# A change to a kernel

A Trainium2 kernel in raw Bass. Each change is traced through the code before it is run; then its result is given, and at the end why.

## The inputs

From the reference program:

~~~python
kernel_name = 'mk_flamingo_gated_d1_seqx_r8_52c833'
~~~

The reference program's inputs, by name, type and shape:

~~~text
x: float32 [64, 64, 256]
ctx_512: float32 [64, 64, 64]
g_xattn: float32 [1]
g_ffn: float32 [1]
L0_xattn_Wq: float32 [256, 256]
L0_xattn_Wkv_expand: float32 [512, 64]
L0_xattn_Wout: float32 [256, 256]
L0_ffn_W_up: float32 [1024, 256]
L0_ffn_b_up: float32 [1024]
L0_ffn_W_down: float32 [128, 1024]
L0_ffn_b_down: float32 [128]
L0_ffn_W_q: float32 [1024, 128]
L0_ffn_keys: float32 [8, 45, 2, 64]
L0_ffn_down_embed: float32 [2048, 128]
L0_ffn_up_embed: float32 [2048, 256]
~~~

## The kernel

This version passes the check below. Parts that the changes do not touch are left out, as marked.

~~~python
import concourse.bass as bass
from concourse import mybir
from contextlib import ExitStack
TOKENS, DM, CTX = 4096, 256, 64
SEQ, HEADS, HD = 64, 16, 16
DUP, DP = 1024, 128
RH, NK, K8 = 8, 45, 8
SLOTS = RH * K8
NE, R = 2048, 128
C = NE // R
TILE = 128
TILES = TOKENS // TILE
Q = TILE // 2
EPS = 1e-5
MASKED = -1e30
def flamingo_layer(nc, x, ctx_512, g_xattn, g_ffn, Wq, Wkv, Wout, W_up, b_up, W_down, b_down, W_r,
                   keys, down_embed, up_embed, out):
    F, H, U = mybir.dt.float32, mybir.dt.bfloat16, mybir.dt.uint32
    ALU, ACT, AX = mybir.AluOpType, mybir.ActivationFunctionType, mybir.AxisListType
    x_d = x.rearrange("b s d -> (b s) d").rearrange("(t p) d -> t p d", p=TILE)
    ctx_d = ctx_512.rearrange("b s d -> (b s) d").rearrange("(t p) d -> t p d", p=TILE)
    out_d = out.rearrange("b s d -> (b s) d").rearrange("(t p) d -> t p d", p=TILE)
    rows_d = nc.dram_tensor("expert_rows", (2, Q, 2, SLOTS), H, kind="Internal").ap()
    es = ExitStack()
    with es:
        def sb(name, shape, dt=F):
            return es.enter_context(nc.sbuf_tensor(name, shape, dt))
        def sem(name):
            return es.enter_context(nc.semaphore(name))
        ident = sb("ident", [128, 128])
        ident_h = sb("ident_h", [128, 128], H)
        causal = sb("causal", [128, 8, SEQ], H)
        head_of = sb("head_of", [128, 8])
        col_iota = sb("col_iota", [128, C], H)
        a_iota = sb("a_iota", [128, K8, 2 * SLOTS], H)
        p_iota = sb("p_iota", [128, 1])
        minus_half = sb("minus_half", [128, 1])
        gates = sb("gates", [128, 2])
        bup_sb = sb("bup_sb", [128, DUP // 128])
# ... lines 40 to 57 left out
        rstdb = sb("rstdb", [128, 1])
        xn1 = sb("xn1", [128, DM])
        xn = sb("xn", [128, DM])
        xnT = sb("xnT", [128, 2, TILE])
        ctxT = sb("ctxT", [CTX, 2, 2, SEQ])
        qT = sb("qT", [128, 2, TILE])
        k_diag = sb("k_diag", [128, 2, 2, 8, SEQ])
        v_diag = sb("v_diag", [128, 2, 8, 2, HD + 1])
        smax = sb("smax", [128, HEADS])
        P = sb("P", [128, HEADS, SEQ])
        PT = sb("PT", [128, 8, TILE])
        rsum = sb("rsum", [128, 8, 2, 1])
        oT = sb("oT", [128, 2, TILE])
        x1 = sb("x1", [128, 2, DM])
        xn2T = sb("xn2T", [128, 2, TILE])
        up_pre = P[:, :, :].rearrange("p h k -> p (h k)").rearrange("p (a t) -> p a t", a=8)
        up_t = PT
        up_act = PT
        hT = sb("hT", [DP, TILE])
        sims = sb("sims", [128, 2, 2 * RH, NK])
        z = sb("z", [R, 2, TILE, C])
        zl = sb("zl", [R, 2, TILE, C])
        zll = sb("zll", [R, 2, TILE, C], H)
        x1k = sb("x1k", [128, 2, DM])
        top = sb("top", [128, 2 * RH, K8])
# ... lines 83 to 114 left out
        banks = [es.enter_context(nc.psum_tensor(f"bank{i}", [128, 512], F)) for i in range(8)]
        bT, bD, bG0, bG1, bS0, bS1, bP0, bP1 = banks
        bG, bS, bP = (bG0, bG1), (bS0, bS1), (bP0, bP1)
        wq_n = P[:, 0:8, :].rearrange("p h k -> p (h k)").rearrange("p (a k) -> p a k", a=2)
        wo_n = P[:, 8:16, :].rearrange("p h k -> p (h k)").rearrange("p (a k) -> p a k", a=2)
        wkv_n = PT[:, 0:2, :].rearrange("p a b -> p (a b)").rearrange("p (a k) -> p a k", a=4)
        z_flat = [z[:, n, :, :].rearrange("p t c -> p (t c)") for n in range(2)]
        zl_flat = [zl[:, n, :, :].rearrange("p t c -> p (t c)") for n in range(2)]
# ... lines 123 to 126 left out
        de_n = zl_flat[0].rearrange("p (c d) -> p c d", c=C)
        keysT = z_flat[1][:, 1024:2048].rearrange("p (h n) -> p h n", h=8)[:, :, 0:NK]
        S = {n: sem(n) for n in (
            "wq_in wkvo_in wup_in wdn_in router_in de_in ue_in small_in "
            "const_step ident_ok consts gate_done wT_pe wT_dve wT_act simw_pe simw_done "
            "x_in0 x_in1 ctx_in0 ctx_in1 stats stats2 eps_ok rstd_ok xn_ok xT_pe xT_sb ctxT_sb q_pe v_pe q_sb v_sb0 v_sb1 "
            "kdiag s_pe0 s_pe1 max0 max1 exp0 exp1 pt_pe0 pt_pe1 pt_sb0 pt_sb1 av_pe rs_ok o_ok "
            "oT_pe oT_sb wo_pe x1_ok lstats lstats2 leps_ok lrstd_ok xn2_ok x2T_pe x2T_sb "
            "up_pe0 up_pe1 pre0 pre1 tanh0 tanh1 act0 act1 hid_pe hid_sb sim_pe0 sim_pe1 sim_sb0 sim_sb1 "
            "z_pe0 z_pe1 z_pe2 z_pe3 z_sb0 z_sb1 z_sb2 z_sb3 "
            "zl_ok zll_ok x1k_ok top_v top_i rep_ok sums_ok best_v best_i b_ok ab_ok eq_ok pick_ok tree4 tree2 xy_ok "
            "e_ok rci_ok rh_ok rdup_ok dif_ok ex_ok exs_ok exr_ok p_ok sm_pe sm_ok rows_out "
            "rows_in0 rows_in1 hotrT0 hotrT1 hotr_in0 hotr_in1 hotc g_pe0 g_pe1 g_pe2 g_pe3 gm0 gm1 gm2 gm3 zs0 zs1 zs2 zs3 zp_ok zt_ok u_ok uh1 uh2 uh3 ul_ok "
            "uc0 uc1 uc2 w_pe0 w_pe1 w_pe2 w_pe3 w_sb0 w_sb1 w_sb2 w_sb3 out_pe y_ok y_out0 y_out1 settled"
        ).split()}
        class Tile:
            def __init__(self, eng, t, count, pair):
                self.eng, self.t, self.pair, self.count = eng, t, pair, count
                self.later = not isinstance(t, int)
            def wait(self, name):
                self.eng.wait_ge(S[name], self.count(1))
            def wait_apart(self, name):
                self.wait(name)
                self.eng.sem_inc(S["settled"], 1)
            def wait_dma(self, name, n=1):
                self.eng.wait_ge(S[name], 16 * n * self.count(1))
            def wait_dma_side(self, name):
                self.eng.wait_ge(S[name], 16 * (self.pair + 1))
            def free(self, name, n=1):
                if self.later or self.t > 0:
                    self.eng.wait_ge(S[name], n * self.count(0))
            def free_apart(self, name, n=1):
                if self.later or self.t > 0:
                    self.eng.wait_ge(S[name], n * self.count(0))
                    self.eng.sem_inc(S["settled"], 1)
            def free2(self, name, apart=False):
                if self.later or self.t > 1:
                    self.eng.wait_ge(S[name], self.count(-1))
                    if apart:
                        self.eng.sem_inc(S["settled"], 1)
            def free_dma_side(self, name):
                if self.later or self.pair > 0:
                    self.eng.wait_ge(S[name], 16 * self.pair)
        DEPTH = 5
        def one_turn(eng, turn, i):
            tiles = [Tile(eng, i - d, lambda k, t=i - d: t + k, (i - d) // 2) if 0 <= i - d < TILES else None
                     for d in range(DEPTH)]
            turn(*tiles, (i - 1) % 2)
        def start(eng, turn, i):
            one_turn(eng, turn, i)
        def pipeline(eng, turn):
            def at(i):
                one_turn(eng, turn, i)
# ... lines 180 to 189 left out
        def top_half(ap):
            return ap.bitcast(H)[:, :, 1::2]
# ... lines 192 to 209 left out
        ATTENTION, OTHERS = range(0, 3), range(3, len(list(weight_groups())))
# ... lines 211 to 225 left out
        def _(sp):
            def turn(L, A, Fw, B, Ct, side):
# ... lines 228 to 239 left out
                if B:
                    B.wait_apart("rh_ok")
                    for half in range(2):
                        sp.dma_start(rows_d[side, :, half, :], r_h[half * Q:half * Q + Q, :]).then_inc(S["rows_out"], 16)
                    B.wait_dma("rows_out", 2)
                    sp.sem_inc(S["settled"], 1)
# ... lines 246 to 259 left out
            sp.dma_start(wkv_n, Wkv.rearrange("(a p) k -> p a k", p=128)).then_inc(S["wkvo_in"], 16)
            sp.dma_start(bup_sb[:, :], b_up.rearrange("(a p) -> p a", p=128), allow_slow_non_contiguous=True).then_inc(S["small_in"], 16)
            sp.dma_start(bdn_sb[:, :], b_down.rearrange("(p a) -> p a", a=1)).then_inc(S["small_in"], 16)
            sp.dma_start(gates[:, 0:1], g_xattn.rearrange("(a b) -> a b", b=1).to_broadcast([128, 1])).then_inc(S["small_in"], 16)
# ... lines 264 to 279 left out
        def _(pool):
            def turn(L, A, Fw, B, Ct, side):
                if B:
                    B.wait("z_sb3")
                    B.free2("g_pe3")
                    if Ct:
                        Ct.wait("uc2")
                    nc.gpsimd.tensor_tensor(zl[:, side, :, :], z[:, side, :, :], top_half(z[:, side, :, :]), ALU.subtract).then_inc(S["zl_ok"], 1)
                if B:
                    B.wait("zl_ok")
                    nc.gpsimd.tensor_tensor(zll[:, side, :, :], zl[:, side, :, :], top_half(zl[:, side, :, :]), ALU.subtract).then_inc(S["zll_ok"], 1)
                if A:
                    A.wait("leps_ok")
                    nc.gpsimd.tensor_tensor(rstdb[:, :], vepsb[:, :], minus_half[:, :], ALU.pow).then_inc(S["lrstd_ok"], 1)
                if L:
                    L.wait("eps_ok")
                    nc.gpsimd.tensor_tensor(rstd[:, :], veps[:, :], minus_half[:, :], ALU.pow).then_inc(S["rstd_ok"], 1)
            steps = [0]
            def step(ins):
                ins.then_inc(S["const_step"], 1)
                steps[0] += 1
                pool.wait_ge(S["const_step"], steps[0])
            small = dict(allow_small_or_imprecise_dtypes=True)
            step(nc.gpsimd.memset(ident[:, :], 0.0))
            step(nc.gpsimd.memset(minus_half[:, :], -0.5))
            nc.gpsimd.affine_select(out=ident[:, :], in_=ident[:, :], compare_op=ALU.not_equal, fill=1.0,
                                    base=0, pattern=[[-1, 128]], channel_multiplier=1).then_inc(S["ident_ok"], 1)
            start(pool, turn, 0)
            step(nc.gpsimd.memset(causal[:, :, :], 0.0))
            step(nc.gpsimd.memset(head_of[:, :], 1.0))
            step(nc.gpsimd.memset(v_diag[:, :, :, :, :], 0.0))
            for s in range(2):
                rows = causal[s * SEQ:s * SEQ + SEQ, :, :]
                step(nc.gpsimd.affine_select(out=rows, in_=rows, compare_op=ALU.is_ge, fill=MASKED,
                                             base=0, pattern=[[0, 8], [-1, SEQ]], channel_multiplier=1))
            for odd in range(2):
                step(nc.gpsimd.memset(v_diag[odd * 64:odd * 64 + 64, :, :, odd, HD:HD + 1], 1.0))
            step(nc.gpsimd.affine_select(out=head_of[:, :], in_=head_of[:, :], compare_op=ALU.is_ge, fill=0.0,
                                         base=0, pattern=[[-HD, 8]], channel_multiplier=1))
            step(nc.gpsimd.affine_select(out=head_of[:, :], in_=head_of[:, :], compare_op=ALU.is_ge, fill=0.0,
                                         base=HD - 1, pattern=[[HD, 8]], channel_multiplier=-1))
            pool.wait_ge(S["ident_ok"], 1)
            nc.gpsimd.tensor_copy(ident_h[:, :], ident[:, :]).then_inc(S["consts"], 1)
            start(pool, turn, 1)
            step(nc.gpsimd.memset(uc[:, :, :, :], 0.0))
            step(nc.gpsimd.iota(col_iota[:, :], pattern=[[1, C]], base=0, channel_multiplier=0, **small))
            step(nc.gpsimd.iota(a_iota[:, :, :], pattern=[[1, K8], [0, 2 * SLOTS]], base=0, channel_multiplier=0, **small))
            nc.gpsimd.iota(p_iota[:, :], pattern=[[0, 1]], base=0, channel_multiplier=1, **small).then_inc(S["consts"], 1)
            pool.wait_ge(S["simw_done"], 1)
            pipeline(pool, turn)
        @block.scalar
        def _(act):
            def turn(L, A, Fw, B, Ct, side):
                def copy(dst, src, done, scale=1.0):
                    nc.scalar.activation(dst, src, ACT.Copy, scale=scale).then_inc(S[done], 1)
                def up_bias(n):
                    Fw.wait(f"up_pe{n}")
                    Fw.wait("pt_pe1")
                    Fw.wait("av_pe")
                    for m in range(4):
                        c = 4 * n + m
                        last = nc.scalar.activation(up_pre[:, c, :], bS[n][:, 128 * m:128 * m + 128], ACT.Identity,
                                                    bias=bup_sb[:, c:c + 1])
                    last.then_inc(S[f"pre{n}"], 1)
                def up_tanh(n):
                    Fw.wait(f"pre{n}")
                    nc.scalar.activation(up_t[:, 4 * n:4 * n + 4, :], up_pre[:, 4 * n:4 * n + 4, :], ACT.Tanh,
                                         scale=0.5).then_inc(S[f"tanh{n}"], 1)
                def values(odd):
                    rows = slice(odd * 64, odd * 64 + 64)
                    A.wait("v_pe")
                    A.free("av_pe")
                    copy(v_diag[rows, :, :, odd, 0:HD],
                         bP0[rows, :].rearrange("k (b h o d) -> k b h o d", b=2, h=8, o=2)[:, :, :, odd, :], f"v_sb{odd}")
                def similarities(s):
                    Fw.free2("top_i")
                    Fw.wait(f"sim_pe{s}")
                    copy(sims[:, 1 - side, RH * s:RH * s + RH, :], bP[s][:, 0:RH * NK].rearrange("t (h k) -> t h k", h=RH), f"sim_sb{s}")
                def exps(half):
                    A.wait(f"max{half}")
                    if Fw:
                        Fw.wait("act1")
                    for h in range(8 * half, 8 * half + 8):
                        last = nc.scalar.activation(P[:, h, :], bS[half][:, SEQ * (h % 8):SEQ * (h % 8) + SEQ], ACT.Exp,
                                                    bias=smax[:, h:h + 1])
                    last.then_inc(S[f"exp{half}"], 1)
                def probs_T(n):
                    A.wait(f"pt_pe{n}")
                    if Fw:
                        Fw.wait("hid_pe")
                    copy(PT[:, 4 * n:4 * n + 4, :], bP[n][:, :].rearrange("p (a t) -> p a t", a=4), f"pt_sb{n}")
                def coef_copy(k):
                    Ct.wait(f"w_pe{k}")
                    if k == 0:
                        Ct.free("out_pe")
                    copy(coef[:, :, :, 16 * k:16 * k + 16], bG[k % 2][:, :].rearrange("r (q h c) -> r c h q", q=16, h=2), f"w_sb{k}")
                def z_copy(n):
                    if n == 0:
                        Fw.free2("g_pe3")
                        Fw.free2("zll_ok")
                    Fw.wait(f"z_pe{n}")
                    copy(z[:, 1 - side, :, 4 * n:4 * n + 4], bS[n % 2][:, :].rearrange("r (c t) -> r t c", c=4), f"z_sb{n}")
                if A:
                    A.wait("xT_pe")
                    A.free("q_pe")
                    copy(xnT[:, :, :], bT[:, 0:256].rearrange("p (a t) -> p a t", a=2), "xT_sb")
                    A.wait("xT_pe")
                    A.free("v_pe")
                    copy(ctxT[:, :, :, :], bT[0:CTX, 256:384].rearrange("l (b k) -> l b k", b=2)
                         .unsqueeze(2).to_broadcast([CTX, 2, 2, SEQ]), "ctxT_sb")
                if Fw:
                    up_bias(0)
                    up_tanh(0)
                if A:
                    A.wait("q_pe")
                    A.free("s_pe1")
                    copy(qT[:, :, :], bD[:, 0:256].rearrange("p (a t) -> p a t", a=2), "q_sb")
                    A.wait("q_pe")
                    A.free("s_pe1")
                    for h in range(8):
                        last = nc.scalar.activation(k_diag[:, :, :, h, :], bD[:, 256:512].rearrange("p (a b k) -> p a b k", a=2, b=2),
                                                    ACT.Copy, scale=head_of[:, h:h + 1])
                    last.then_inc(S["kdiag"], 1)
                    values(0)
                if Fw:
                    up_bias(1)
                if B:
                    B.wait("x1_ok")
                    B.free_dma_side(f"y_out{side}")
                    copy(x1k[:, side, :], x1[:, side, :], "x1k_ok")
                if Fw:
                    up_tanh(1)
                if A:
                    values(1)
                    exps(0)
                if Fw:
                    Fw.wait("hid_pe")
                    Fw.free("z_pe3")
                    nc.scalar.activation(hT[:, :], bD[:, 0:TILE], ACT.Identity, bias=bdn_sb[:, 0:1]).then_inc(S["hid_sb"], 1)
                if Ct:
                    Ct.wait("zp_ok")
                    nc.scalar.activation(zt[:, :], zp[:, :], ACT.Tanh, scale=0.5).then_inc(S["zt_ok"], 1)
                if Fw:
                    similarities(0)
                if A:
                    exps(1)
                if Fw:
                    similarities(1)
                    z_copy(0)
                if A:
                    probs_T(0)
                    probs_T(1)
                if Fw:
                    z_copy(1)
                if Ct:
                    coef_copy(0)
                    coef_copy(1)
                    coef_copy(2)
                if A:
                    A.wait("oT_pe")
                    A.free("wo_pe")
                    copy(oT[:, :, :], bT[:, 0:256].rearrange("p (a t) -> p a t", a=2), "oT_sb")
                if Ct:
                    coef_copy(3)
                if Fw:
                    z_copy(2)
                    z_copy(3)
                if B:
                    B.wait("top_i")
                    B.free("pick_ok")
                    copy(top_rep[:, :, :, :], topi[:, :, :].rearrange("p l a -> p a l").unsqueeze(3).to_broadcast([128, K8, 2 * RH, K8]), "rep_ok")
                    B.wait("dif_ok")
                    B.free("p_ok")
                    nc.scalar.activation(ex[:, :, :], dif[:, :, :], ACT.Exp).then_inc(S["ex_ok"], 1)
                if A:
                    A.wait("x2T_pe")
                    A.free("up_pe1")
                    copy(xn2T[:, :, :], bT[:, 0:256].rearrange("p (a t) -> p a t", a=2), "x2T_sb")
                if B:
                    B.wait("sm_pe")
# ... lines 460 to 465 left out
                    last.then_inc(S["sm_ok"], 1)
            act.wait_ge(S["small_in"], 64)
            nc.scalar.activation(gates[:, :], gates[:, :], ACT.Tanh).then_inc(S["gate_done"], 1)
            act.wait_ge(S["gate_done"], 1)
            nc.scalar.activation(gates[:, 1:2], gates[:, 1:2], ACT.Copy, scale=0.5).then_inc(S["gate_done"], 1)
            start(act, turn, 0)
            move_weights(act, 1, ATTENTION)
            start(act, turn, 1)
            move_weights(act, 1, OTHERS)
            act.wait_ge(S["simw_done"], 1)
            pipeline(act, turn)
        @block.vector
        def _(dve):
            def turn(L, A, Fw, B, Ct, side):
                cs = 1 - side
                def gathered(k):
                    Ct.wait(f"g_pe{k}")
                    Ct.wait("hotc")
                    if k < 2:
                        Ct.free(f"zs{k + 2}")
                    else:
                        Ct.wait(f"zs{k - 2}")
                    for half in range(2):
                        rows = slice(64 * half, 64 * half + 64)
                        last = nc.vector.tensor_tensor(picked[rows, k % 2, :, :],
                                                       bG[k % 2][rows, :].rearrange("s (q h c) -> s q h c", q=16, h=2)[:, :, half, :],
                                                       hot_c[rows, 16 * k:16 * k + 16, :], ALU.mult)
                    last.then_inc(S[f"gm{k}"], 1)
                def gathered_sum(k):
                    Ct.wait(f"gm{k}")
                    nc.vector.tensor_reduce(zs[:, 16 * k:16 * k + 16], picked[:, k % 2, :, :], AX.X, ALU.add).then_inc(S[f"zs{k}"], 1)
                def hot_T(part):
                    qs = slice(part * Q // 2, (part + 1) * Q // 2)
                    Ct.wait_dma(f"rows_in{part}")
                    nc.vector.tensor_scalar(hot_rT[:, qs, :], hot_rT[:, qs, :], p_iota[:, 0:1], None, ALU.is_equal).then_inc(S[f"hotrT{part}"], 1)
                def coef_parts(n):
                    Ct.wait(f"uh{n + 1}")
                    Ct.free("w_pe3")
                    for half in range(2):
                        rows = slice(64 * half, 64 * half + 64)
                        last = nc.vector.tensor_tensor(uc[rows, n, :, C * half:C * half + C].rearrange("s q (c b) -> s q c b", b=2),
                                                       hot_c[rows, :, :].rearrange("s q (c b) -> s q c b", b=2),
                                                       u_h[rows, n, :, :].unsqueeze(2).to_broadcast([64, Q, C // 2, 2]), ALU.mult)
                    last.then_inc(S[f"uc{n}"], 1)
                def scores_max(half):
                    hs = slice(8 * half, 8 * half + 8)
                    A.wait(f"s_pe{half}")
                    nc.vector.reduce_max(smax[:, hs], bS[half][:, :].rearrange("p (h k) -> p h k", h=8), AX.X,
                                         negate=True).then_inc(S[f"max{half}"], 1)
                def up_silu(n):
                    Fw.wait(f"tanh{n}")
                    nc.vector.scalar_tensor_tensor(up_act[:, 4 * n:4 * n + 4, :], up_t[:, 4 * n:4 * n + 4, :], 1.0,
                                                   up_pre[:, 4 * n:4 * n + 4, :], ALU.add, ALU.mult).then_inc(S[f"act{n}"], 1)
                av = bD[:, 0:8 * 2 * (HD + 1)].rearrange("q (h o d) -> q h o d", h=8, o=2)
                if Ct:
                    Ct.wait("sm_ok")
# ... lines 522 to 525 left out
                    hot_T(0)
                if Fw:
                    up_silu(0)
                if Ct:
                    hot_T(1)
                    gathered(0)
                    gathered_sum(0)
                if A:
                    scores_max(0)
                if Ct:
                    gathered(1)
                if Fw:
                    up_silu(1)
                if Ct:
                    gathered_sum(1)
                    gathered(2)
                    gathered(3)
                    gathered_sum(2)
                    gathered_sum(3)
                    Ct.wait("zs3")
                    nc.vector.tensor_tensor(zp[:, :], zs[:, :], p_sm[:, cs, :], ALU.mult).then_inc(S["zp_ok"], 1)
                if Ct:
                    Ct.wait("zt_ok")
                    nc.vector.scalar_tensor_tensor(u[:, :], zt[:, :], 1.0, zp[:, :], ALU.add, ALU.mult).then_inc(S["u_ok"], 1)
                if A:
                    scores_max(1)
                if Ct:
                    Ct.wait("u_ok")
                    nc.vector.tensor_copy(u_h[:, 0, :, :], u[:, :].unsqueeze(2).to_broadcast([128, Q, 2])).then_inc(S["uh1"], 1)
                    Ct.wait("uh1")
                    nc.vector.tensor_tensor(u_l[:, :], u[:, :], u_h[:, 0, :, 0], ALU.subtract).then_inc(S["ul_ok"], 1)
                    Ct.wait("ul_ok")
# ... lines 558 to 574 left out
                if A:
                    A.wait("av_pe")
                    nc.vector.reciprocal(rsum[:, :, :, :], av[:, :, :, HD:HD + 1]).then_inc(S["rs_ok"], 1)
                if B:
                    B.wait_apart("best_v")
# ... lines 580 to 582 left out
                if A:
                    A.wait("rs_ok")
                    A.free("x2T_pe")
                    nc.vector.tensor_tensor(xn[:, :].rearrange("q (h o d) -> q h o d", h=8, o=2), av[:, :, :, 0:HD],
                                            rsum[:, :, :, :].to_broadcast([128, 8, 2, HD]), ALU.mult).then_inc(S["o_ok"], 1)
                if B:
                    B.wait_apart("top_v")
# ... lines 590 to 656 left out
                if B:
                    B.wait("ex_ok")
                    nc.vector.reduce_sum(exs[:, :, 0], ex[:, :, :], AX.X).then_inc(S["exs_ok"], 1)
                    B.wait("exs_ok")
                    nc.vector.reciprocal(exr[:, :, :], exs[:, :, :]).then_inc(S["exr_ok"], 1)
# ... lines 662 to 698 left out
        def _(pe):
            mm = nc.tensor.matmul
            def turn(L, A, Fw, B, Ct, side):
                cs = 1 - side
                def gather(k):
                    if k % 2 == 0:
                        Ct.wait(f"hotrT{k // 2}")
                    if k == 0:
                        Ct.wait("zll_ok")
                        Ct.free("y_ok")
                    elif k == 1:
                        Ct.wait("sm_ok")
                    if k >= 2:
                        Ct.wait(f"gm{k - 2}")
                    parts = [zz[:, cs, :, :].bitcast(H)[:, :, 1::2] for zz in (z, zl)] + [zll[:, cs, :, :]]
                    for q in range(16 * k, 16 * k + 16):
                        for n, part in enumerate(parts):
                            last = mm(bG[k % 2][:, 32 * (q - 16 * k):32 * (q - 16 * k) + 32], hot_rT[:, q, :],
                                      part.rearrange("r (h q) c -> r h q c", h=2)[:, :, q, :], start=(n == 0), stop=(n == 2))
                    last.then_inc(S[f"g_pe{k}"], 1)
                def scatter(k):
                    if k == 0:
                        for n in range(3):
                            Ct.wait(f"uc{n}")
                    Ct.wait_dma(f"hotr_in{k // 2}")
                    Ct.wait(f"gm{k + 2}" if k < 2 else f"w_sb{k - 2}")
                    for q in range(16 * k, 16 * k + 16):
                        for n in range(3):
                            last = mm(bG[k % 2][:, 32 * (q - 16 * k):32 * (q - 16 * k) + 32], hot_r[:, q, :], uc[:, n, q, :],
                                      start=(n == 0), stop=(n == 2))
                    last.then_inc(S[f"w_pe{k}"], 1)
                def up(n):
                    Fw.wait("x2T_sb")
                    Fw.free(f"z_sb{2 + n}")
                    for m in range(4):
                        c = 4 * n + m
                        for k in range(2):
                            last = mm(bS[n][:, 128 * m:128 * m + 128], WupT[:, k, 128 * c:128 * c + 128], xn2T[:, k, :],
                                      start=(k == 0), stop=(k == 1))
                    last.then_inc(S[f"up_pe{n}"], 1)
                def scores(half):
                    A.wait("q_sb")
                    if Fw:
                        Fw.wait(f"pre{half}")
                    mm(bS[half][:, :], ident_h[:, :], causal[:, :, :].rearrange("p h k -> p (h k)"), start=True, stop=False)
                    A.wait("kdiag")
                    for s in range(2):
                        last = mm(bS[half][64 * s:64 * s + 64, :], qT[:, half, 64 * s:64 * s + 64],
                                  k_diag[:, half, s, :, :].rearrange("p h k -> p (h k)"), start=False, stop=True)
                    last.then_inc(S[f"s_pe{half}"], 1)
                def dense(n):
                    Fw.wait("hid_sb")
                    if n >= 2:
                        Fw.wait(f"z_sb{n - 2}")
                    elif A:
                        A.wait(f"exp{n}")
                    for m in range(4):
                        c = 4 * n + m
                        last = mm(bS[n % 2][:, 128 * m:128 * m + 128], deT[:, R * c:R * c + R], hT[:, :], start=True, stop=True)
                    last.then_inc(S[f"z_pe{n}"], 1)
                def similarity(s):
                    Fw.wait("hid_sb")
                    if s == 0 and A:
                        A.wait("v_sb0")
                        A.wait("v_sb1")
                    if s == 1:
                        Fw.wait("pt_sb1")
                    mm(bP[s][:, 0:RH * NK], hT[:, :], simW[:, s, :], start=True, stop=True).then_inc(S[f"sim_pe{s}"], 1)
                def probs_T(n):
                    A.wait(f"exp{n}")
                    if Fw:
                        Fw.wait(f"sim_sb{n}")
                    for j in range(4):
                        hp = 4 * n + j
                        last = nc.tensor.transpose(bP[n][:, 128 * j:128 * j + 128],
                                                   P[:, 2 * hp:2 * hp + 2, :].rearrange("p h k -> p (h k)"), ident[:, :])
                    last.then_inc(S[f"pt_pe{n}"], 1)
                if A:
                    A.wait("xn_ok")
                    A.wait_dma_side(f"ctx_in{side}")
                    A.free("x2T_sb")
                    for k in range(2):
                        nc.tensor.transpose(bT[:, 128 * k:128 * k + 128], xn1[:, 128 * k:128 * k + 128], ident[:, :])
# ... lines 782 to 784 left out
                if A:
                    A.wait("xT_sb")
                    A.wait("ctxT_sb")
                    A.free("x1_ok")
                    for m in range(2):
                        mm(bD[:, 256 + 128 * m:384 + 128 * m], WkvT[:, 128 * m:128 * m + 128], ctxT[:, :, 0, :], start=True, stop=True)
                    for m in range(2):
                        for k in range(2):
                            last = mm(bD[:, 128 * m:128 * m + 128], WqT[:, k, 128 * m:128 * m + 128], xnT[:, k, :], start=(k == 0), stop=(k == 1))
                    last.then_inc(S["q_pe"], 1)
                if Fw:
                    up(1)
                if A:
                    A.free("pt_sb0")
                    A.wait("ctxT_sb")
                    for s in range(2):
                        last = mm(bP0[:, 256 * s:256 * s + 256], ctxT[:, s, :, :].rearrange("l d k -> l (d k)"), WkvT[:, DM:2 * DM],
                                  start=True, stop=True)
                    last.then_inc(S["v_pe"], 1)
                if Ct:
                    gather(0)
                if A:
                    scores(0)
                if Ct:
                    gather(1)
                    gather(2)
                    gather(3)
                if Fw:
                    if A:
                        A.wait("q_sb")
                    for c in range(DUP // 128):
                        if c % 4 == 0:
                            Fw.wait(f"act{c // 4}")
                        last = mm(bD[:, 0:TILE], WdT[:, c, :], up_act[:, c, :], start=(c == 0), stop=(c == DUP // 128 - 1))
                    last.then_inc(S["hid_pe"], 1)
                if A:
                    scores(1)
                if Fw:
                    similarity(0)
                    similarity(1)
                if A:
                    probs_T(0)
                if Fw:
                    dense(0)
                    dense(1)
                if A:
                    probs_T(1)
                if Fw:
                    dense(2)
                if A:
                    A.wait("pt_sb0")
                    A.wait("pt_sb1")
                    A.wait("v_sb1")
                    A.wait("q_sb")
                    if Fw:
                        Fw.wait("hid_sb")
                    for s in range(2):
                        for hp in range(8):
                            last = mm(bD[64 * s:64 * s + 64, 34 * hp:34 * hp + 34], PT[:, hp, 64 * s:64 * s + 64],
                                      v_diag[:, s, hp, :, :].rearrange("p o d -> p (o d)"), start=True, stop=True)
                    last.then_inc(S["av_pe"], 1)
                if Ct:
                    scatter(0)
                    scatter(1)
                    scatter(2)
                if A:
                    A.wait("o_ok")
                    for k in range(2):
                        last = nc.tensor.transpose(bT[:, 128 * k:128 * k + 128], xn[:, 128 * k:128 * k + 128], ident[:, :])
# ... lines 854 to 856 left out
                if A:
                    A.wait("oT_sb")
                    for k in range(2):
                        last = mm(bD[:, 0:DM], oT[:, k, :], WoT[:, k, :], start=(k == 0), stop=(k == 1))
                    last.then_inc(S["wo_pe"], 1)
                if Fw:
# ... lines 863 to 883 left out
            def transpose_weights(numbers):
                for n in numbers:
                    arrived, transfers, srcs, dst, scale = groups[n]
                    pe.wait_ge(S[arrived], 16 * transfers)
                    if n >= 8:
                        pe.wait_ge(S["wT_act" if n % 2 else "wT_dve"], (n - 8) // 2 + 1)
                    for j, s in enumerate(srcs):
                        rows = s.shape[0]
                        last = nc.tensor.transpose(banks[n % 8][0:s.shape[1], 128 * j:128 * j + rows], s, ident[0:rows, 0:rows])
                    last.then_inc(S["wT_pe"], 1)
# ... lines 894 to 911 left out
_INS = ["x", "ctx_512", "g_xattn", "g_ffn", "L0_xattn_Wq", "L0_xattn_Wkv_expand", "L0_xattn_Wout", "L0_ffn_W_up",
        "L0_ffn_b_up", "L0_ffn_W_down", "L0_ffn_b_down", "L0_ffn_W_q", "L0_ffn_keys", "L0_ffn_down_embed",
        "L0_ffn_up_embed"]
def kernel(**inputs):
# ... lines 916 to 921 left out
    for name in _INS:
        a = _np.ascontiguousarray(inputs[name])
        arrays[f"in_{name}"] = a
        args.append(nc.dram_tensor(f"in_{name}", a.shape, _mybir.dt.from_np(a.dtype), kind="ExternalInput").ap())
    args.append(nc.dram_tensor("out", (64, 64, 256), _mybir.dt.float32, kind="ExternalOutput").ap())
# ... lines 927 to 930 left out
~~~

## The check

Each version is built for the chip and then run in the instruction-level simulator with its race detector on. The run must end, and the outputs must be finite and agree with the reference within bounds. A version can fail by a data race, a semaphore race, a deadlock, NaN or inf, wrong values, a read of memory that it has not written, or a refusal by the build. The simulator fills memory that was never written with NaN and refuses most reads of bytes that still belong to an earlier tile.

## Change 1, to the kernel above

~~~diff
--- before.py
+++ after.py
@@ -30,7 +30,7 @@
         ident = sb("ident", [128, 128])
         ident_h = sb("ident_h", [128, 128], H)
         causal = sb("causal", [128, 8, SEQ], H)
-        head_of = sb("head_of", [128, 8])
+        head_of = sb("head_of", [128, 4])
         col_iota = sb("col_iota", [128, C], H)
         a_iota = sb("a_iota", [128, K8, 2 * SLOTS], H)
         p_iota = sb("p_iota", [128, 1])
@@ -61,18 +61,18 @@
         xnT = sb("xnT", [128, 2, TILE])
         ctxT = sb("ctxT", [CTX, 2, 2, SEQ])
         qT = sb("qT", [128, 2, TILE])
-        k_diag = sb("k_diag", [128, 2, 2, 8, SEQ])
+        k_diag = sb("k_diag", [128, 2, 2, 4, SEQ])
         v_diag = sb("v_diag", [128, 2, 8, 2, HD + 1])
         smax = sb("smax", [128, HEADS])
         P = sb("P", [128, HEADS, SEQ])
         PT = sb("PT", [128, 8, TILE])
+        up_act = sb("up_act", [128, 8, TILE])
         rsum = sb("rsum", [128, 8, 2, 1])
         oT = sb("oT", [128, 2, TILE])
         x1 = sb("x1", [128, 2, DM])
         xn2T = sb("xn2T", [128, 2, TILE])
         up_pre = P[:, :, :].rearrange("p h k -> p (h k)").rearrange("p (a t) -> p a t", a=8)
-        up_t = PT
-        up_act = PT
+        up_t = up_act
         hT = sb("hT", [DP, TILE])
         sims = sb("sims", [128, 2, 2 * RH, NK])
         z = sb("z", [R, 2, TILE, C])
@@ -314,10 +314,12 @@
                                              base=0, pattern=[[0, 8], [-1, SEQ]], channel_multiplier=1))
             for odd in range(2):
                 step(nc.gpsimd.memset(v_diag[odd * 64:odd * 64 + 64, :, :, odd, HD:HD + 1], 1.0))
-            step(nc.gpsimd.affine_select(out=head_of[:, :], in_=head_of[:, :], compare_op=ALU.is_ge, fill=0.0,
-                                         base=0, pattern=[[-HD, 8]], channel_multiplier=1))
-            step(nc.gpsimd.affine_select(out=head_of[:, :], in_=head_of[:, :], compare_op=ALU.is_ge, fill=0.0,
-                                         base=HD - 1, pattern=[[HD, 8]], channel_multiplier=-1))
+            for s in range(2):
+                rows = head_of[s * 64:s * 64 + 64, :]
+                step(nc.gpsimd.affine_select(out=rows, in_=rows, compare_op=ALU.is_ge, fill=0.0,
+                                             base=0, pattern=[[-HD, 4]], channel_multiplier=1))
+                step(nc.gpsimd.affine_select(out=rows, in_=rows, compare_op=ALU.is_ge, fill=0.0,
+                                             base=HD - 1, pattern=[[HD, 4]], channel_multiplier=-1))
             pool.wait_ge(S["ident_ok"], 1)
             nc.gpsimd.tensor_copy(ident_h[:, :], ident[:, :]).then_inc(S["consts"], 1)
             start(pool, turn, 1)
@@ -335,7 +337,7 @@
                 def up_bias(n):
                     Fw.wait(f"up_pe{n}")
                     Fw.wait("pt_pe1")
-                    Fw.wait("av_pe")
+                    Fw.free("hid_pe")
                     for m in range(4):
                         c = 4 * n + m
                         last = nc.scalar.activation(up_pre[:, c, :], bS[n][:, 128 * m:128 * m + 128], ACT.Identity,
@@ -358,15 +360,14 @@
                 def exps(half):
                     A.wait(f"max{half}")
                     if Fw:
-                        Fw.wait("act1")
+                        Fw.wait(f"act{half}")
                     for h in range(8 * half, 8 * half + 8):
-                        last = nc.scalar.activation(P[:, h, :], bS[half][:, SEQ * (h % 8):SEQ * (h % 8) + SEQ], ACT.Exp,
-                                                    bias=smax[:, h:h + 1])
+                        col = 256 * half + SEQ * (h % 4)
+                        last = nc.scalar.activation(P[:, h, :], bS[h % 8 // 4][:, col:col + SEQ], ACT.Exp, bias=smax[:, h:h + 1])
                     last.then_inc(S[f"exp{half}"], 1)
                 def probs_T(n):
                     A.wait(f"pt_pe{n}")
-                    if Fw:
-                        Fw.wait("hid_pe")
+                    A.free("av_pe")
                     copy(PT[:, 4 * n:4 * n + 4, :], bP[n][:, :].rearrange("p (a t) -> p a t", a=4), f"pt_sb{n}")
                 def coef_copy(k):
                     Ct.wait(f"w_pe{k}")
@@ -396,22 +397,24 @@
                     copy(qT[:, :, :], bD[:, 0:256].rearrange("p (a t) -> p a t", a=2), "q_sb")
                     A.wait("q_pe")
                     A.free("s_pe1")
-                    for h in range(8):
+                    for h in range(4):
                         last = nc.scalar.activation(k_diag[:, :, :, h, :], bD[:, 256:512].rearrange("p (a b k) -> p a b k", a=2, b=2),
                                                     ACT.Copy, scale=head_of[:, h:h + 1])
                     last.then_inc(S["kdiag"], 1)
+                if Fw:
+                    up_bias(1)
+                    up_tanh(1)
+                if A:
                     values(0)
-                if Fw:
-                    up_bias(1)
+                    values(1)
                 if B:
                     B.wait("x1_ok")
                     B.free_dma_side(f"y_out{side}")
                     copy(x1k[:, side, :], x1[:, side, :], "x1k_ok")
-                if Fw:
-                    up_tanh(1)
-                if A:
-                    values(1)
+                if A:
                     exps(0)
+                    exps(1)
+                    probs_T(0)
                 if Fw:
                     Fw.wait("hid_pe")
                     Fw.free("z_pe3")
@@ -419,18 +422,14 @@
                 if Ct:
                     Ct.wait("zp_ok")
                     nc.scalar.activation(zt[:, :], zp[:, :], ACT.Tanh, scale=0.5).then_inc(S["zt_ok"], 1)
-                if Fw:
+                if A:
+                    probs_T(1)
+                if Fw:
+                    z_copy(0)
+                    z_copy(1)
                     similarities(0)
-                if A:
-                    exps(1)
-                if Fw:
                     similarities(1)
-                    z_copy(0)
-                if A:
-                    probs_T(0)
-                    probs_T(1)
-                if Fw:
-                    z_copy(1)
+                    z_copy(2)
                 if Ct:
                     coef_copy(0)
                     coef_copy(1)
@@ -442,7 +441,6 @@
                 if Ct:
                     coef_copy(3)
                 if Fw:
-                    z_copy(2)
                     z_copy(3)
                 if B:
                     B.wait("top_i")
@@ -508,10 +506,12 @@
                                                        u_h[rows, n, :, :].unsqueeze(2).to_broadcast([64, Q, C // 2, 2]), ALU.mult)
                     last.then_inc(S[f"uc{n}"], 1)
                 def scores_max(half):
-                    hs = slice(8 * half, 8 * half + 8)
                     A.wait(f"s_pe{half}")
-                    nc.vector.reduce_max(smax[:, hs], bS[half][:, :].rearrange("p (h k) -> p h k", h=8), AX.X,
-                                         negate=True).then_inc(S[f"max{half}"], 1)
+                    for g in range(2):
+                        h = 8 * half + 4 * g
+                        last = nc.vector.reduce_max(smax[:, h:h + 4], bS[g][:, 256 * half:256 * half + 256].rearrange("p (h k) -> p h k", h=4),
+                                                    AX.X, negate=True)
+                    last.then_inc(S[f"max{half}"], 1)
                 def up_silu(n):
                     Fw.wait(f"tanh{n}")
                     nc.vector.scalar_tensor_tensor(up_act[:, 4 * n:4 * n + 4, :], up_t[:, 4 * n:4 * n + 4, :], 1.0,
@@ -529,13 +529,15 @@
                 if Ct:
                     hot_T(1)
                     gathered(0)
+                if A:
+                    scores_max(0)
+                if Fw:
+                    up_silu(1)
+                if Ct:
                     gathered_sum(0)
-                if A:
-                    scores_max(0)
-                if Ct:
                     gathered(1)
-                if Fw:
-                    up_silu(1)
+                if A:
+                    scores_max(1)
                 if Ct:
                     gathered_sum(1)
                     gathered(2)
@@ -547,8 +549,6 @@
                 if Ct:
                     Ct.wait("zt_ok")
                     nc.vector.scalar_tensor_tensor(u[:, :], zt[:, :], 1.0, zp[:, :], ALU.add, ALU.mult).then_inc(S["u_ok"], 1)
-                if A:
-                    scores_max(1)
                 if Ct:
                     Ct.wait("u_ok")
                     nc.vector.tensor_copy(u_h[:, 0, :, :], u[:, :].unsqueeze(2).to_broadcast([128, Q, 2])).then_inc(S["uh1"], 1)
@@ -736,38 +736,43 @@
                             last = mm(bS[n][:, 128 * m:128 * m + 128], WupT[:, k, 128 * c:128 * c + 128], xn2T[:, k, :],
                                       start=(k == 0), stop=(k == 1))
                     last.then_inc(S[f"up_pe{n}"], 1)
-                def scores(half):
+                def scores():
                     A.wait("q_sb")
-                    if Fw:
-                        Fw.wait(f"pre{half}")
-                    mm(bS[half][:, :], ident_h[:, :], causal[:, :, :].rearrange("p h k -> p (h k)"), start=True, stop=False)
+                    for g in range(2):
+                        if Fw:
+                            Fw.wait(f"pre{g}")
+                        mm(bS[g][:, :], ident_h[:, :], causal[:, :, :].rearrange("p h k -> p (h k)"), start=True, stop=False)
                     A.wait("kdiag")
-                    for s in range(2):
-                        last = mm(bS[half][64 * s:64 * s + 64, :], qT[:, half, 64 * s:64 * s + 64],
-                                  k_diag[:, half, s, :, :].rearrange("p h k -> p (h k)"), start=False, stop=True)
-                    last.then_inc(S[f"s_pe{half}"], 1)
+                    for half in range(2):
+                        for g in range(2):
+                            rows = slice(64 * g, 64 * g + 64)
+                            for s in range(2):
+                                last = mm(bS[g][64 * s:64 * s + 64, 256 * half:256 * half + 256], qT[rows, half, 64 * s:64 * s + 64],
+                                          k_diag[rows, half, s, :, :].rearrange("p h k -> p (h k)"), start=False, stop=True)
+                        last.then_inc(S[f"s_pe{half}"], 1)
                 def dense(n):
                     Fw.wait("hid_sb")
                     if n >= 2:
                         Fw.wait(f"z_sb{n - 2}")
                     elif A:
-                        A.wait(f"exp{n}")
+                        A.wait("exp1")
                     for m in range(4):
                         c = 4 * n + m
                         last = mm(bS[n % 2][:, 128 * m:128 * m + 128], deT[:, R * c:R * c + R], hT[:, :], start=True, stop=True)
                     last.then_inc(S[f"z_pe{n}"], 1)
                 def similarity(s):
                     Fw.wait("hid_sb")
-                    if s == 0 and A:
-                        A.wait("v_sb0")
-                        A.wait("v_sb1")
-                    if s == 1:
-                        Fw.wait("pt_sb1")
+                    Fw.free(f"sim_sb{s}")
+                    if A:
+                        A.wait(f"pt_sb{s}")
                     mm(bP[s][:, 0:RH * NK], hT[:, :], simW[:, s, :], start=True, stop=True).then_inc(S[f"sim_pe{s}"], 1)
                 def probs_T(n):
                     A.wait(f"exp{n}")
+                    if n == 0:
+                        A.wait("v_sb0")
+                        A.wait("v_sb1")
                     if Fw:
-                        Fw.wait(f"sim_sb{n}")
+                        Fw.free(f"sim_sb{n}")
                     for j in range(4):
                         hp = 4 * n + j
                         last = nc.tensor.transpose(bP[n][:, 128 * j:128 * j + 128],
@@ -796,6 +801,8 @@
                     up(1)
                 if A:
                     A.free("pt_sb0")
+                    if Fw:
+                        Fw.free("sim_sb0")
                     A.wait("ctxT_sb")
                     for s in range(2):
                         last = mm(bP0[:, 256 * s:256 * s + 256], ctxT[:, s, :, :].rearrange("l d k -> l (d k)"), WkvT[:, DM:2 * DM],
@@ -804,11 +811,13 @@
                 if Ct:
                     gather(0)
                 if A:
-                    scores(0)
+                    scores()
                 if Ct:
                     gather(1)
                     gather(2)
                     gather(3)
+                if A:
+                    probs_T(0)
                 if Fw:
                     if A:
                         A.wait("q_sb")
@@ -818,19 +827,10 @@
                         last = mm(bD[:, 0:TILE], WdT[:, c, :], up_act[:, c, :], start=(c == 0), stop=(c == DUP // 128 - 1))
                     last.then_inc(S["hid_pe"], 1)
                 if A:
-                    scores(1)
-                if Fw:
-                    similarity(0)
-                    similarity(1)
-                if A:
-                    probs_T(0)
+                    probs_T(1)
                 if Fw:
                     dense(0)
                     dense(1)
-                if A:
-                    probs_T(1)
-                if Fw:
-                    dense(2)
                 if A:
                     A.wait("pt_sb0")
                     A.wait("pt_sb1")
@@ -843,6 +843,10 @@
                             last = mm(bD[64 * s:64 * s + 64, 34 * hp:34 * hp + 34], PT[:, hp, 64 * s:64 * s + 64],
                                       v_diag[:, s, hp, :, :].rearrange("p o d -> p (o d)"), start=True, stop=True)
                     last.then_inc(S["av_pe"], 1)
+                if Fw:
+                    similarity(0)
+                    similarity(1)
+                    dense(2)
                 if Ct:
                     scatter(0)
                     scatter(1)
~~~

### Trace

1. Hunks in order.
- `head_of` shrinks to [128,4], `k_diag` to [128,2,2,4,64].
- `up_act` becomes its own [128,8,128] fp32 tensor; `up_t` aliases it, no longer `PT`.
- `head_of` selects run per 64-partition half; `const_step`.
- `up_bias`: `Fw.wait("av_pe")` becomes `Fw.free("hid_pe")`.
- `exps`: waits `act{half}`; reads `bS[h%8//4]` at `256*half+64*(h%4)`.
- ACT `probs_T`: `A.free("av_pe")` replaces `Fw.wait("hid_pe")`.
- `k_diag` loop runs 4 heads; ACT order changes for `values`, `exps`, `probs_T`, `z_copy`, `similarities`.
- `scores_max`: two reductions, one per bank; DVE order changes.
- PE `scores()`: both halves go into both `bS0` and `bS1`, split by columns; `s_pe0`, `s_pe1`.
- `dense` waits `exp1`; `similarity`, `probs_T` and the `v_pe` matmuls get new waits on `bP0`/`bP1`.
- PE order: `similarity(0,1)` and `dense(2)` move after `av_pe`.

2. Space. `up_act` adds 8·128·4 = 4096 bytes. `k_diag` falls from 8192 to 4096 bytes and `head_of` by 16. The net is −16 bytes per partition.

3. Layout and values. `bD[:,256:512]` holds K features 128a+p; head 8a+p//16. Within the half starting at 64g, the two selects keep 16j ≤ p−64g ≤ 16j+15, taking the channel index as relative to the slice. The `causal` selects, with base 0 on rows `s*64`, need that same reading to give a causal mask for the second sequence. So `k_diag[64g+.., half, s, j, :]` is head 8·half+4g+j. `scores` writes it to `bS[g]` columns 256·half+64j. For h=5: `bS[1]`, col 64, which is g=1, j=1. For h=10: `bS[0]`, col 256+128=384, which is half 1, j=2. `smax[:, 8*half+4*g : +4]` agrees. The mask is eight equal 64-column copies, so any column group is masked properly.

4. Operands and written-bits. `qT[rows]` and `k_diag[rows]` both start at partition 64g, K=64, N=256, output at partition 64s. Row tile g always writes bank `bS[g]`, so different row tiles use different banks. The mask matmul has `start=True` over the whole bank and all later ones have `start=False` on disjoint regions. Each has `stop=True`, which the Trainium skill's "PSUM — Partial Sum Buffer" says leaves the bits alone. On the chip the sums come out as mask plus score.

5. Bank sharing between the two halves. PE order in `scores()`: mask→bS0, mask→bS1, then half 0: (g0,s0), (g0,s1), (g1,s0), (g1,s1), and `s_pe0` rises on the fourth. Half 1 follows with no wait: four more fp32 matmuls into `bS0[0:64,256:512]`, `bS0[64:128,256:512]`, then the same in `bS1`. `s_pe1` rises on the last.

On DVE, `scores_max(0)` has only `A.wait("s_pe0")` and then reads `bS[0][:, 0:256]` and `bS[1][:, 0:256]`, all 128 partitions. Is there anything that holds this read until half 1 has been written? Its DVE predecessor is `gathered(0)`, which waits `g_pe0`; `gather(0)` is issued before `scores()` on PE, so it orders nothing about half 1. On the first trip with tile A=0, `Ct` and `Fw` are None. DVE has no other work ahead in the printed part, waits for `s_pe0` ≥ 1, and starts at once while PE streams half 1 into the same banks and quadrants.

The bytes are disjoint: columns 0:256 against 256:512. The Trainium skill's "PSUM — Partial Sum Buffer" states that a TensorE write and a VectorE or ScalarE read on one bank and quadrant collide even on disjoint columns, and that the guard must be by bank and quadrant, not by address. In the earlier code each half owned its bank, so `s_pe{half}` closed that bank. Now `s_pe0` closes neither. This is an unordered pair on every tile, from tile 0.

6. The same banks on ACT. `exps(0)` waits `max0` (and `act0` when Fw exists), then reads `bS0` and `bS1` columns 0:256. `max0` descends from `s_pe0` only, so this read is unordered with PE's half 1 as well. No wait on `exp0` exists there. The same page counts ScalarE read against VectorE read as a collision. A second bank conflict, later in the turn.

7. Deadlock, one full turn (Fw tile t, A tile t+1).
- PE `scores` needs `q_sb`, `pre0`, `pre1`, `kdiag`; ACT issues all before `values`, and `up_pe1` precedes `scores` on PE.
- ACT `exps(1)` needs `max1` and `act1`. DVE reaches `scores_max(1)` after `up_silu(1)` (`tanh1`, early on ACT) and `gathered(1)` (`g_pe1`, after `scores`). None needs later ACT work.
- PE `gather(2)`, `gather(3)` need `gm0`, `gm1`, both produced without `exp`.
- PE `probs_T(0)` needs `exp0`, `v_sb0/1`; ACT then copies on `pt_pe0`, then waits `hid_pe`, next on PE.
- ACT `zt` needs `zp_ok`, which follows `g_pe3`.
- `dense(0,1)` need `hid_sb`, `exp1`; `av` needs `pt_sb1`; `similarity` follows; `dense(2)` needs `z_sb0`. ACT's order `z_copy(0)`, `z_copy(1)`, `similarities`, `z_copy(2)` matches.
No cycle in the printed lines. PE lines 854–856 and 863–883, DVE 558–574, `pipeline` and `move_weights` are left out.

8. `up_act`. First written by `up_tanh(0)`, under `up_t`, before `up_silu` reads it. The reader of tile t−1 is the `hid_pe` group; `Fw.free("hid_pe")` in `up_bias` waits for count t ahead of it. Closed by that line.

9. `P`/`up_pre`. `up_pre[:, c, :]` is heads 2c, 2c+1, so `exps(0)` overwrites c=0..3, read by `up_silu(0)`; `Fw.wait("act0")` covers exactly those, and `act0` follows `tanh0`. `up_bias` still waits `pt_pe1` before overwriting `P`.

10. `PT`, `bP0`, `bP1`. `A.free("av_pe")` guards `PT` against the previous tile's matmuls. The `v_pe` write to `bP0` has `Fw.free("sim_sb0")`, count t, which is the previous turn's similarity of tile t−1. In the turn with A=1, Fw=0 no similarity has run yet. `probs_T(0)` waits `v_sb0/1`; `similarity(s)` waits `pt_sb{s}` of A. On the last Fw turn, without A, tile 31's `pt_sb{s}` was issued on ACT a turn earlier, and `x2T_sb` follows `av_pe`, which waited on both. The `bP` accesses are ordered.

11. `bS` reuse. `dense(0,1)` wait `exp1`; `exp1` follows `max1`, and ScalarE's queue is strict FIFO behind `exps(0)`. `scores` waits `pre0`, `pre1`; `up` keeps `free("z_sb2/3")`. `bD`: the `hid` group overwrites columns 0:128 after `q_sb`; `av` writes 0:272, after `scores` waited on `kdiag`.

12. Weighing. Space, layout and the wait graph hold in the printed lines. The fault expected first is step 5: `scores_max(0)` reads `bS0`/`bS1` on `s_pe0` alone while the half 1 matmuls write the same banks, unordered on every schedule from tile 0. Step 6 adds two more conflicts behind it. The forecast is a PSUM bank conflict; a pass would need the conflict on disjoint columns to go unflagged.

Verdict before the run: it fails with a data race (chance of passing: 22 in 100).

### Result

The version failed with a data race.

~~~text
PsumBankConflict: PSUM bank conflict (core 0): DVE READ(bank4) and the earlier PE WRITE(bank4) both use PSUM bank 4, partitions 0-31, and nothing orders them: the earlier instruction is PE instruction #30 and engine DVE is only synchronized with PE instructions through #29.
Prior Instruction I-3096 :  PE Matmult out=[dt.float32@bank4_set+256:[[512, 64], [1, 256]]] in=[dt.float32@k_diag_set+512:[[1024, 64], [1, 256]], dt.float32@qT_set+128:[[256, 64], [1, 64]]] start_tensor_calc=False stop_tensor_calc=True tile_size=(64, 64) tile_position=(0, 0) 
Current Instruction I-1463 : DVE TensorReduce wait:S[s_pe0]>=1 out=[dt.float32@smax_set:[[16, 128], [1, 4]]] in=[dt.float32@bank4_set:[[512, 128], [64, 4], [1, 64]]] op=AluOpType.max axis=AxisListType.X negate=True 
Prior Instruction Traceback:
  File
~~~

## Why change 1 failed

Another version passed the same check. Against the failing version (the hunks that bear on the fault; 3 others are left out):

~~~diff
--- before.py
+++ after.py
@@ -130,7 +130,7 @@
             "wq_in wkvo_in wup_in wdn_in router_in de_in ue_in small_in "
             "const_step ident_ok consts gate_done wT_pe wT_dve wT_act simw_pe simw_done "
             "x_in0 x_in1 ctx_in0 ctx_in1 stats stats2 eps_ok rstd_ok xn_ok xT_pe xT_sb ctxT_sb q_pe v_pe q_sb v_sb0 v_sb1 "
-            "kdiag s_pe0 s_pe1 max0 max1 exp0 exp1 pt_pe0 pt_pe1 pt_sb0 pt_sb1 av_pe rs_ok o_ok "
+            "kdiag s_pe max0 max1 exp0 exp1 pt_pe0 pt_pe1 pt_sb0 pt_sb1 av_pe rs_ok o_ok "
             "oT_pe oT_sb wo_pe x1_ok lstats lstats2 leps_ok lrstd_ok xn2_ok x2T_pe x2T_sb "
             "up_pe0 up_pe1 pre0 pre1 tanh0 tanh1 act0 act1 hid_pe hid_sb sim_pe0 sim_pe1 sim_sb0 sim_sb1 "
             "z_pe0 z_pe1 z_pe2 z_pe3 z_sb0 z_sb1 z_sb2 z_sb3 "
@@ -360,15 +360,15 @@
                 def exps(half):
                     A.wait(f"max{half}")
                     if Fw:
-                        Fw.wait(f"act{half}")
-                    for h in range(8 * half, 8 * half + 8):
-                        col = 256 * half + SEQ * (h % 4)
-                        last = nc.scalar.activation(P[:, h, :], bS[h % 8 // 4][:, col:col + SEQ], ACT.Exp, bias=smax[:, h:h + 1])
+                        Fw.wait("act1")
+                    for n in range(8):
+                        h = 8 * (n // 4) + 4 * half + n % 4
+                        last = nc.scalar.activation(P[:, h, :], bS[half][:, SEQ * n:SEQ * n + SEQ], ACT.Exp, bias=smax[:, h:h + 1])
                     last.then_inc(S[f"exp{half}"], 1)
                 def probs_T(n):
                     A.wait(f"pt_pe{n}")
                     A.free("av_pe")
-                    copy(PT[:, 4 * n:4 * n + 4, :], bP[n][:, :].rearrange("p (a t) -> p a t", a=4), f"pt_sb{n}")
+                    copy(PT[:, :, :].rearrange("p (a g j) t -> p g a j t", a=2, g=2)[:, n, :, :, :], bP[n][:, :].rearrange("p (a j t) -> p a j t", a=2, j=2), f"pt_sb{n}")
                 def coef_copy(k):
                     Ct.wait(f"w_pe{k}")
                     if k == 0:
@@ -506,12 +506,10 @@
                                                        u_h[rows, n, :, :].unsqueeze(2).to_broadcast([64, Q, C // 2, 2]), ALU.mult)
                     last.then_inc(S[f"uc{n}"], 1)
                 def scores_max(half):
-                    A.wait(f"s_pe{half}")
-                    for g in range(2):
-                        h = 8 * half + 4 * g
-                        last = nc.vector.reduce_max(smax[:, h:h + 4], bS[g][:, 256 * half:256 * half + 256].rearrange("p (h k) -> p h k", h=4),
-                                                    AX.X, negate=True)
-                    last.then_inc(S[f"max{half}"], 1)
+                    A.wait("s_pe")
+                    nc.vector.reduce_max(smax[:, :].rearrange("p (a g h) -> p g a h", a=2, g=2)[:, half, :, :],
+                                         bS[half][:, :].rearrange("p (a h k) -> p a h k", a=2, h=4), AX.X,
+                                         negate=True).then_inc(S[f"max{half}"], 1)
                 def up_silu(n):
                     Fw.wait(f"tanh{n}")
                     nc.vector.scalar_tensor_tensor(up_act[:, 4 * n:4 * n + 4, :], up_t[:, 4 * n:4 * n + 4, :], 1.0,
@@ -738,24 +734,24 @@
                     last.then_inc(S[f"up_pe{n}"], 1)
                 def scores():
                     A.wait("q_sb")
+                    A.wait("kdiag")
                     for g in range(2):
                         if Fw:
                             Fw.wait(f"pre{g}")
                         mm(bS[g][:, :], ident_h[:, :], causal[:, :, :].rearrange("p h k -> p (h k)"), start=True, stop=False)
-                    A.wait("kdiag")
                     for half in range(2):
                         for g in range(2):
                             rows = slice(64 * g, 64 * g + 64)
                             for s in range(2):
                                 last = mm(bS[g][64 * s:64 * s + 64, 256 * half:256 * half + 256], qT[rows, half, 64 * s:64 * s + 64],
-                                          k_diag[rows, half, s, :, :].rearrange("p h k -> p (h k)"), start=False, stop=True)
-                        last.then_inc(S[f"s_pe{half}"], 1)
+                                          k_diag[rows, half, s, :, :].rearrange("p h k -> p (h k)"), start=False, stop=half == 1)
+                    last.then_inc(S["s_pe"], 1)
                 def dense(n):
                     Fw.wait("hid_sb")
                     if n >= 2:
                         Fw.wait(f"z_sb{n - 2}")
                     elif A:
-                        A.wait("exp1")
+                        A.wait(f"exp{n}")
                     for m in range(4):
                         c = 4 * n + m
                         last = mm(bS[n % 2][:, 128 * m:128 * m + 128], deT[:, R * c:R * c + R], hT[:, :], start=True, stop=True)
~~~

`scores()` puts both halves into both banks, split by columns, and raises `s_pe0` on the last matmul of half 0. Half 1 follows with no wait. The message names its first matmul: `bank4_set+256`, `qT_set+128` (half 1, g 0, s 0). Bank 4 is `bS0`. PE #29 likely carries the `s_pe0` increment; #30 is the named write. `scores_max(0)` waits only `S[s_pe0]>=1`, then reads columns 0:256 of `bS0` on all 128 partitions, so both touch partitions 0-31 unordered.

The rule comes from the Trainium skill's "PSUM — Partial Sum Buffer", and the message agrees: two engines on one bank and quadrant collide even at disjoint columns. A chip would be harmed too when the accesses overlap: an error status, and mostly wrong data for the reader. The original kernel was protected because each half filled its own `bS[half]`.

The repair is a cure. One `last.then_inc(S["s_pe"], 1)` follows all eight score matmuls, and `scores_max` waits on `A.wait("s_pe")`. `scores_max(half)` and `exps(half)` each read only `bS[half]`, and `exps(half)` follows `max{half}`, so VectorE and ScalarE no longer meet in a bank either.

The trace in hindsight. The forecast was right. Step 5 decided it: `scores_max(0)` on `s_pe0` against half 1's write to `bS0[0:64,256:512]`, the pair the message names. The result settles step 12's doubt: disjoint columns are flagged. Step 6's two conflicts were not reached by the run; the passing version has neither, since `max{half}` descends from `s_pe` and each reader keeps to one bank. Step 3 assumed a slice-relative channel index; no printed hunk of the passing version changes those selects (three hunks are left out), and it matched the reference in the simulator. Step 5's "no other work ahead" and step 7's deadlock trace rested on left-out DVE and PE lines and on `pipeline`; the failing version's later turns are not run.

To carry over. When a change splits matmul output by columns across shared PSUM banks, check each completion semaphore by bank and quadrant: a reader must wait for the last matmul into that bank, or the later matmuls must wait for the reader, and VectorE and ScalarE readers of it must be ordered with each other.
